# A change to a kernel

A Trainium2 kernel in raw Bass. Each change is traced through the code before it is run; then its result is given, and at the end why.

## The inputs

From the reference program:

~~~python
kernel_name = 'mk_dlrm_tower_d1_rec_r8_ef8a60'
~~~

The reference program's inputs, by name, type and shape:

~~~text
dense_ctx: float32 [2048, 16]
ids: int32 [2048, 32]
tbl_0: float32 [125000, 64]
tbl_1: float32 [12500, 64]
tbl_2: float32 [12500, 64]
tbl_3: float32 [1250, 64]
tbl_4: float32 [1250, 64]
tbl_5: float32 [125000, 64]
tbl_6: float32 [12500, 64]
tbl_7: float32 [12500, 64]
tbl_8: float32 [1000, 64]
tbl_9: float32 [125000, 64]
tbl_10: float32 [12500, 64]
tbl_11: float32 [12500, 64]
tbl_12: float32 [1000, 64]
tbl_13: float32 [1000, 64]
tbl_14: float32 [1250, 64]
tbl_15: float32 [12500, 64]
tbl_16: float32 [1000, 64]
tbl_17: float32 [12500, 64]
tbl_18: float32 [1250, 64]
tbl_19: float32 [1000, 64]
tbl_20: float32 [1000, 64]
tbl_21: float32 [1250, 64]
tbl_22: float32 [1000, 64]
tbl_23: float32 [1250, 64]
tbl_24: float32 [1000, 64]
tbl_25: float32 [1250, 64]
tbl_26: float32 [1000, 64]
tbl_27: float32 [1000, 64]
tbl_28: float32 [1000, 64]
tbl_29: float32 [1250, 64]
tbl_30: float32 [1250, 64]
tbl_31: float32 [1000, 64]
W_top1: float32 [512, 512]
b_top1: float32 [512]
W_top2: float32 [512, 256]
b_top2: float32 [256]
W_top3: float32 [256, 1]
L0_rec_kernel: float32 [64, 496, 64]
~~~

## The kernel

This version passes the check below. Lines that stand in the diff are not repeated here, as marked.

~~~python
from contextlib import ExitStack
import concourse.bass as bass
from concourse import mybir
F32 = mybir.dt.float32
F32R = mybir.dt.float32r
I32 = mybir.dt.int32
ALU = mybir.AluOpType
ACT = mybir.ActivationFunctionType
B, F, E = 2048, 32, 64
DENSE, H1, H2 = 16, 512, 256
P = 128
# ... lines 12 to 78 stand in the diff
        for r in range(P):
            column_tile, s, half = r // 32, r % 32 // 2, r % 2
            quad = kb * Z_QUADS + s
            if quad < QUADS:
                group = DUO[2 * quad + column_tile // 2][column_tile % 2]
                rows.append(field_pairs(group)[half])
            else:
                rows.append(dense)
                dense += 1
    return rows
def dlrm_tower(nc, ids, tables, pair_kernel, dense, w1, b1, w2, b2, w3, z_dram, out):
    with ExitStack() as ctx:
        def psum(name, shape):
            return ctx.enter_context(nc.psum_tensor(name, shape, F32))
        def sem(name):
            return ctx.enter_context(nc.semaphore(name))
        place = [-(-nc.sbuf_base // 32) * 32]
        def sb(name, shape, dt, at=place):
            width = 4
            for s in shape[1:]:
                width *= s
            t = nc.alloc_sbuf_tensor_at(name, shape, dt, offset=at[0])
# ... lines 101 to 114 stand in the diff
        idx = sb("idx", [P, TILES, F], I32)
        identity = sb("identity", [P, P], F32)
        selector = sb("selector", [P, 62], F32)
        w1_sb = sb("w1_sb", [P, 4, H1], F32, freed)
        w2_sb = sb("w2_sb", [P, 4, H2], F32, freed)
        w3_sb = sb("w3_sb", [P, 2], F32, freed)
        b1_sb = sb("b1_sb", [P, 4], F32, freed)
        b2_sb = sb("b2_sb", [P, 2], F32, freed)
        z_sb = sb("z_sb", [P, CHUNKS, Z_BANKS, N], F32, freed)
# ... lines 124 to 149 stand in the diff
        bank_copied = sem("bank_copied")
        bank_spilled = sem("bank_spilled")
        dense_placed = sem("dense_placed")
        weights_landed = sem("weights_landed")
        z_landed = [sem(f"z_landed{c}") for c in range(CHUNKS)]
        h1_ready = sem("h1_ready")
        h1_kept = sem("h1_kept")
        h2_ready = sem("h2_ready")
        h2_kept = sem("h2_kept")
        y_ready = sem("y_ready")
        y_kept = sem("y_kept")
        out_written = sem("out_written")
        SPILLED = (Z_BANKS - 1 + 4) * 16
        def loaded(p, lo, hi):
            stage = stage_of(p)[0]
            if stage < STAGES:
                return staged[stage][lo:hi, :]
# ... lines 167 to 175 stand in the diff
            nc.gpsimd.memset(identity[:], 0.0).then_inc(identity_cleared, 1)
            pool.wait_ge(identity_cleared, 1)
            nc.gpsimd.affine_select(out=identity[:], in_=identity[:], compare_op=ALU.not_equal, fill=1.0, base=0,
# ... lines 179 to 199 stand in the diff
        @block.sync
        def _(sp):
            for p in range(PIECES):
                stage, uses = stage_of(p)
                if uses > 1:
                    sp.wait_ge(kernel_split, p + 1 - (STAGES if p < EARLY else LATE_STAGES))
                for half in range(2):
                    sp.dma_start(loaded(p, half * E, half * E + E), pair_kernel[p]).then_inc(kernel_landed[stage], 16)
            for q in range(4):
                sp.dma_start(z_dram[Z_BANKS - 1, q * 32 + SUM_ROWS:q * 32 + 32, :],
                             dense[q * 4:q * 4 + 4, :]).then_inc(dense_placed, 16)
            def spill(c, kb):
                sp.wait_ge(bank_copied, c * Z_BANKS + kb + 1)
                if kb < Z_BANKS - 1:
                    sp.dma_start(z_dram[kb, :, bass.ds(c * N, N)], sums[:]).then_inc(bank_spilled, 16)
                else:
                    for q in range(4):
                        sp.dma_start(z_dram[kb, q * 32:q * 32 + SUM_ROWS, bass.ds(c * N, N)],
                                     sums[q * 32:q * 32 + SUM_ROWS, :]).then_inc(bank_spilled, 16)
            for kb in range(Z_BANKS - 1):
                spill(0, kb)
            with sp.Fori(1, CHUNKS) as c:
                spill(c - 1, Z_BANKS - 1)
                for kb in range(Z_BANKS - 1):
                    spill(c, kb)
            sp.wait_ge(duo_ready, (CHUNKS - 1) * DUOS + freed_duo)
            for dst, src in ((w1_sb, w1), (w2_sb, w2), (w3_sb, w3), (b1_sb, b1), (b2_sb, b2)):
                sp.dma_start(dst[:], src).then_inc(weights_landed, 16)
            sp.wait_ge(dense_placed, 4 * 16)
            for c in range(CHUNKS):
                if c == CHUNKS - 1:
                    spill(c, Z_BANKS - 1)
                sp.wait_ge(bank_spilled, (c + 1) * SPILLED)
                sp.dma_start(z_sb[:, c], z_dram[:, :, c * N:c * N + N].rearrange("k p n -> p k n")).then_inc(z_landed[c], 16)
            sp.wait_ge(y_kept, CHUNKS)
            sp.dma_start(out, y_sb[:]).then_inc(out_written, 16)
# ... lines 236 to 271 stand in the diff
                kb, s = quad // Z_QUADS, quad % Z_QUADS
                if s == 0 and not (first and kb < 2):
                    pe.wait_ge(bank_copied, c * Z_BANKS + kb - 1)
                for q in range(4):
                    last = nc.tensor.matmul(sum_ps[kb % 2][32 * q:32 * q + 32, :], selector[:, 30 - 2 * s:62 - 2 * s],
                                            products[:, (2 * quad + q // 2) % 4, q % 2, :],
                                            start=(s == 0), stop=(s == Z_QUADS - 1 or quad == QUADS - 1))
                last.then_inc(quad_summed, 1)
            def chunk(c, first):
                if first:
# ... lines 282 to 311 stand in the diff
            add_up(CHUNKS - 1, QUADS - 1, False)
            def layer1(c):
                pe.wait_ge(z_landed[c], 16)
                for n in range(4):
                    if c:
                        pe.wait_ge(h1_kept, (c - 1) * 4 + n + 1)
                    else:
                        pe.wait_ge(duo_multiplied, CHUNKS * DUOS)
                    for kb in range(4):
                        last = nc.tensor.matmul(y_ps[n // 2][:, n % 2, :], w1_sb[:, kb, n * P:n * P + P],
                                                z_sb[:, c, kb, :], start=(kb == 0), stop=(kb == 3))
                    last.then_inc(h1_ready, 1)
            def layer2(c):
                pe.wait_ge(h1_kept, 4 * c + 4)
                for n in range(2):
                    if c:
                        pe.wait_ge(h2_kept, (c - 1) * 2 + n + 1)
                    else:
                        pe.wait_ge(bank_copied, CHUNKS * Z_BANKS)
                    for kb in range(4):
                        last = nc.tensor.matmul(sum_ps[n][:], w2_sb[:, kb, n * P:n * P + P], h1_sb[:, c % 2, kb, :],
                                                start=(kb == 0), stop=(kb == 3))
                    last.then_inc(h2_ready, 1)
            def layer3(c):
                pe.wait_ge(h2_kept, 2 * c + 2)
                if c >= 2:
                    pe.wait_ge(y_kept, c - 1)
                for kb in range(2):
                    last = nc.tensor.matmul(turned[c % 2][0:1, :], w3_sb[:, kb:kb + 1], h2_sb[:, c % 2, kb, :],
                                            start=(kb == 0), stop=(kb == 1))
                last.then_inc(y_ready, 1)
            pe.wait_ge(weights_landed, 5 * 16)
            for step in range(CHUNKS + 2):
                if step < CHUNKS:
                    layer1(step)
                if 1 <= step <= CHUNKS:
                    layer2(step - 1)
                if step >= 2:
# ... lines 350 to 420 stand in the diff
                chunk(c, False)
            copy_bank(CHUNKS - 1, Z_BANKS - 1, False)
            def keep1(c):
                if c >= 2:
                    act.wait_ge(h2_ready, 2 * (c - 1))
                for n in range(4):
                    act.wait_ge(h1_ready, 4 * c + n + 1)
                    nc.scalar.activation(h1_sb[:, c % 2, n, :], y_ps[n // 2][:, n % 2, :], ACT.Relu,
                                         bias=b1_sb[:, n:n + 1]).then_inc(h1_kept, 1)
            def keep2(c):
                if c >= 2:
                    act.wait_ge(y_ready, c - 1)
                for n in range(2):
                    act.wait_ge(h2_ready, 2 * c + n + 1)
                    nc.scalar.activation(h2_sb[:, c % 2, n, :], sum_ps[n][:], ACT.Relu,
                                         bias=b2_sb[:, n:n + 1]).then_inc(h2_kept, 1)
            act.wait_ge(weights_landed, 5 * 16)
            for step in range(CHUNKS + 1):
                if step < CHUNKS:
                    keep1(step)
                if step >= 1:
# ... lines 442 to 460 stand in the diff
                dve.wait_ge(duo_ready, c * DUOS + d + 1)
                s0, s1 = (slot_of(g) for g in DUO[d])
                if s0 == s1:
                    for bank in range(2):
                        last = nc.vector.tensor_tensor(products[:, d % 4, bank, :], y_ps[d % 2][:, bank, :],
                                                       multiplier[:, s0, :], ALU.mult)
                else:
                    last = nc.vector.tensor_tensor(products[:, d % 4], y_ps[d % 2][:],
                                                   multiplier[:, s0:s1 + 1:s1 - s0, :], ALU.mult)
# ... lines 470 to 481 stand in the diff
                    elif d in NEXT_SPLIT:
                        with dve.If(c < CHUNKS - 1):
                            split(c + 1, NEXT_SPLIT[d])
# ... lines 485 to 493 stand in the diff
                chunk(c, False)
            for c in range(CHUNKS):
                dve.wait_ge(y_ready, c + 1)
                nc.vector.tensor_copy(y_sb[:, c * N:c * N + N], turned[c % 2][0:1, :]).then_inc(y_kept, 1)
def kernel(**inputs):
    import numpy as np
    import concourse.bacc as bacc
    from concourse.bass_utils import run_bass_kernel_spmd
    pair_number = {}
    for i in range(F):
# ... lines 504 to 514 stand in the diff
    b1 = np.ascontiguousarray(np.asarray(inputs["b_top1"]).reshape(4, P).T)
    b2 = np.ascontiguousarray(np.asarray(inputs["b_top2"]).reshape(2, P).T)
    dense = np.ascontiguousarray(np.asarray(inputs["dense_ctx"]).T)
    arrays = {"ids": ids, "pair_kernel": pair_kernel, "dense": dense, "w1": w1, "b1": b1, "w2": w2, "b2": b2, "w3": w3}
    for f in range(F):
        arrays[f"tbl_{f}"] = np.ascontiguousarray(inputs[f"tbl_{f}"])
    nc = bacc.Bacc("TRN2", target_bir_lowering=False, num_devices=1)
    ap = {n: nc.dram_tensor(n + "_dram", a.shape, mybir.dt.from_np(a.dtype), kind="ExternalInput").ap()
          for n, a in arrays.items()}
    z_dram = nc.dram_tensor("z_dram", (Z_BANKS, P, B), F32, kind="Internal").ap()
    out = nc.dram_tensor("out_dram", (1, B), F32, kind="ExternalOutput").ap()
    dlrm_tower(nc, ap["ids"], [ap[f"tbl_{f}"] for f in range(F)], ap["pair_kernel"], ap["dense"], ap["w1"], ap["b1"],
               ap["w2"], ap["b2"], ap["w3"], z_dram, out)
    r = run_bass_kernel_spmd(nc, [{n + "_dram": a for n, a in arrays.items()}], core_ids=[0])
    return r.results[0]["out_dram"].reshape(B, 1)
~~~

## The check

Each version is built for the chip and then run in the instruction-level simulator with its race detector on. The run must end, and the outputs must be finite and agree with the reference within bounds. A version can fail by a data race, a semaphore race, a deadlock, NaN or inf, wrong values, a read of memory that it has not written, or a refusal by the build. The simulator fills memory that was never written with NaN and refuses most reads of bytes that still belong to an earlier tile.

## Change 1, to the kernel above

~~~diff
--- before.py
+++ after.py
@@ -12,67 +12,97 @@
 N = 512
 CHUNKS = B // N
 TILES = N // P
-LEFT = F // 4
-X_SLOTS = F // 2 - 1
-L_SLOT = X_SLOTS
+PAIRS = F // 2
+X_SLOTS = PAIRS - 1
+AC_SLOT, AD_SLOT = X_SLOTS, X_SLOTS + 1
+FOURS = F // 4
+SLOTS = X_SLOTS + 2
 def group_list():
-    groups = []
-    for j in range(2, F):
-        if j % 4 == 3:
-            groups.append(("left", j, j // 4))
-        groups += [("pair", j, k) for k in range(j // 2)]
-    return groups
+    special = {m: [(4 * m + 1, AC_SLOT, m), (4 * m + 2, AD_SLOT, m)] for m in range(FOURS)}
+    groups = [(3, 0, None)] + special[0] + [(2, 2, None), (3, 2, None), (4, 0, None), (5, 0, None)]
+    for j in range(6, F):
+        if j % 4 == 2:
+            groups += [(j, k, None) for k in range(2)] + special[j // 4]
+            groups += [(j, k, None) for k in range(2, j // 2 - 1)]
+        else:
+            groups += [(j, k, None) for k in range(j // 2)]
+    kept = [(F - 5, k, None) for k in range(PAIRS - 3 - KEPT, PAIRS - 3)]
+    groups = [g for g in groups if g not in kept]
+    at = groups.index((F - 2, 0, None))
+    groups[at:at] = kept
+    soon = [(F - 1, k, None) for k in range(3)]
+    groups = [g for g in groups if g not in soon]
+    at = groups.index((F - 2, EARLY_LAST, None))
+    return groups[:at] + soon + groups[at:]
+KEPT = 9
+EARLY_LAST = 7
 def slot_of(group):
-    kind, _, k = group
-    return k if kind == "pair" else L_SLOT
+    return group[1]
 def field_pairs(group):
-    kind, j, k = group
-    if kind == "pair":
-        return (2 * k, j), (2 * k + 1, j)
-    return (4 * k, 4 * k + 1), (4 * k + 2, 4 * k + 3)
-def moving_fields(group):
-    kind, j, k = group
-    return (j,) if kind == "pair" else (4 * k + 1, 4 * k + 3)
+    j, s, m = group
+    if m is None:
+        return (2 * s, j), (2 * s + 1, j)
+    return (4 * m, j), (4 * m + (2 if s == AC_SLOT else 3), j)
 GROUPS = group_list()
 DUOS = len(GROUPS) // 2
 QUADS = len(GROUPS) // 4
 DUO = [sorted(GROUPS[2 * d:2 * d + 2], key=slot_of) for d in range(DUOS)]
-REGULAR = [g for g in GROUPS if g[0] == "pair"]
 Z_QUADS = P // 8
 Z_BANKS = -(-QUADS // Z_QUADS)
 SUM_ROWS = 2 * (QUADS - (Z_BANKS - 1) * Z_QUADS)
-LEFT_COLS = LEFT * 3 * E
 PIECE = 1024
-PIECES = len(GROUPS) * 2 * E // PIECE
+PIECE_GROUPS = PIECE // (2 * E)
+PIECES = len(GROUPS) // PIECE_GROUPS
 STAGES, LATE_STAGES = 4, 2
 EARLY = PIECES - STAGES
 BORROWED_SLOT = X_SLOTS - LATE_STAGES * PIECE // N
-FIRST_BORROWED_FIELD = 2 * BORROWED_SLOT
-ROWS_RING = 8
+ROW_RING = 4
 HALF_RING = 4
+def half_slots():
+    slots = {}
+    for j in range(1, F):
+        if j % 4 >= 2 and j < F - 2:
+            slots[j] = j % 4 - 2
+        elif j < 20:
+            slots[j] = 3 - j % 4
+        else:
+            slots[j] = 2 + j % 2
+    return slots
+HALF_SLOT = half_slots()
+def predecessor(j):
+    here = [i for i in range(1, j) if HALF_SLOT[i] == HALF_SLOT[j]]
+    if here:
+        return here[-1], 0
+    return [i for i in range(1, F) if HALF_SLOT[i] == HALF_SLOT[j]][-1], 1
 def stage_of(p):
     if p < EARLY:
         return p % STAGES, p // STAGES + 1
     return STAGES + (p - EARLY) % LATE_STAGES, (p - EARLY) // LATE_STAGES + 1
-def kernel_piece(group):
-    return 0 if group[0] == "left" else 1 + REGULAR.index(group) * 2 * E // PIECE
 def duos_where(test):
     return [d for d in range(DUOS) if any(test(g) for g in DUO[d])]
-FIRST_DUO = {j: duos_where(lambda g: j in (g[1],))[0] for j in range(2, F)}
-LAST_MOVING = {j: duos_where(lambda g: j in moving_fields(g))[-1] for j in range(1, F)}
-LAST_READ = {s: duos_where(lambda g: g[0] == "pair" and slot_of(g) == s)[-1] for s in range(X_SLOTS)}
-LEFT_DUO = {m: duos_where(lambda g: g[0] == "left" and g[2] == m)[0] for m in range(LEFT)}
-PIECES_BY = {j: min(PIECES, -(-PIECES * (j + 1) // (FIRST_BORROWED_FIELD - 2))) for j in range(F)}
-NEXT_TURN = {FIRST_DUO[F - 2]: 0, FIRST_DUO[F - 1]: 1, FIRST_DUO[F - 1] + 4: 2, FIRST_DUO[F - 1] + 6: 3}
-NEXT_SPLIT = {FIRST_DUO[F - 1] // 2 * 2 + 6: 1}
-def split_before():
+FIRST_DUO = {q: duos_where(lambda g: g[0] // 2 == q and g[2] is None)[0] for q in range(1, PAIRS)}
+FIRST_DUO[0] = 0
+FIRST_OF = {j: duos_where(lambda g: g[0] == j and g[1] >= 3 or g[0] == j < F - 1)[0] for j in range(1, F)}
+LAST_MOVING = {j: duos_where(lambda g: g[0] == j)[-1] for j in range(1, F)}
+LAST_READ = {s: duos_where(lambda g: slot_of(g) == s)[-1] for s in range(X_SLOTS)}
+SPECIAL_DUO = {m: duos_where(lambda g: g[2] == m)[-1] for m in range(FOURS)}
+PIECES_BY = {q: min(PIECES, -(-PIECES * (q + 1) // (BORROWED_SLOT - 1))) for q in range(PAIRS)}
+def split_schedule():
     at = {}
-    for j in range(4, F):
-        early, late = FIRST_DUO[j - 2] + 2, FIRST_DUO[j]
-        at[j] = min(early - 1, late) if j < 10 else early + early % 2 if early + early % 2 <= late else min(early, late)
+    for q in range(2, PAIRS):
+        first = FIRST_DUO[q]
+        places = [predecessor(2 * q + h) for h in range(2)]
+        free = max([LAST_MOVING[i] + 1 for i, last_chunk in places if not last_chunk] or [0])
+        even = free + 2 + free % 2
+        at[2 * q] = even if even < first else first - 1
+        at[2 * q + 1] = min(at[2 * q] + 2, first)
     return at
-SPLIT_BEFORE = split_before()
-COPY_BEFORE = {kb: DUO[2 * (Z_QUADS * (kb + 1) + 1)][-1][1] + 3 for kb in range(Z_BANKS - 1)}
+SPLIT_BEFORE = split_schedule()
+TURN_BEFORE = {q: 0 if q < 4 else max(FIRST_DUO[q - 2], SPLIT_BEFORE[2 * q - 3]) for q in range(2, PAIRS)}
+TURN_BEFORE[3] = 1
+NEXT_SPLIT = {LAST_MOVING[F - 2] + 2: 1, LAST_MOVING[F - 2] + 5: 2, LAST_MOVING[F - 2] + 6: 3}
+NEXT_TURN = {max(FIRST_DUO[PAIRS - 2], SPLIT_BEFORE[F - 3]): 0, SPLIT_BEFORE[F - 1]: 1, LAST_MOVING[F - 2] + 3: 2}
+COPY_BEFORE = {kb: DUO[2 * (Z_QUADS * (kb + 1) + 1)][-1][0] // 2 + 2 for kb in range(Z_BANKS - 1)}
 def z_rows():
     rows, dense = [], 0
     for kb in range(Z_BANKS):
@@ -101,14 +131,12 @@
             at[0] += -(-width // 32) * 32
             return t
         kernel_at = place[0]
-        k_left = sb("k_left", [P, LEFT, 3, E], F32R)
         freed = [place[0]]
-        k_reg = sb("k_reg", [P, len(REGULAR), 2 * E], F32R)
-        staged = [nc.alloc_sbuf_tensor_at(f"staged{i}", [P, PIECE], F32,
-                                          offset=freed[0] + (EARLY - 1 + i) * 4 * PIECE) for i in range(STAGES)]
-        multiplier = sb("multiplier", [P, X_SLOTS + 1, N], F32)
-        rows = sb("rows", [P, ROWS_RING, TILES, E], F32)
-        doubled = sb("doubled", [P, TILES, 2, E], F32)
+        kernel_sb = sb("kernel_sb", [P, len(GROUPS), 2 * E], F32R)
+        staged = [nc.alloc_sbuf_tensor_at(f"staged{i}", [P, PIECE], F32, offset=kernel_at + (EARLY + i) * 4 * PIECE)
+                  for i in range(STAGES)]
+        multiplier = sb("multiplier", [P, SLOTS, N], F32)
+        rows = sb("rows", [P, ROW_RING, TILES, 2, E], F32)
         halves = sb("halves", [P, HALF_RING, 2, N], F32R)
         products = sb("products", [P, 4, 2, N], F32)
         sums = sb("sums", [P, N], F32)
@@ -124,26 +152,25 @@
         h1_sb = sb("h1_sb", [P, 2, 4, N], F32, freed)
         h2_sb = sb("h2_sb", [P, 2, 2, N], F32, freed)
         y_sb = sb("y_sb", [1, B], F32, freed)
-        freed_groups = -(-(freed[0] - kernel_at - 4 * LEFT_COLS) // (4 * 2 * E))
-        freed_duo = FIRST_DUO[REGULAR[freed_groups][1] + 1]
+        freed_duo = -(-(freed[0] - kernel_at) // (4 * 2 * E * 2))
         y_ps = [psum(f"y_ps{i}", [P, 2, N]) for i in range(2)]
         sum_ps = [psum(f"sum_ps{i}", [P, N]) for i in range(2)]
         turned = [psum(f"turned{i}", [P, N]) for i in range(2)]
         ids_landed = sem("ids_landed")
-        rows_landed = [sem(f"rows_landed{i}") for i in range(ROWS_RING)]
-        rows_doubled = sem("rows_doubled")
+        rows_landed = [sem(f"rows_landed{i}") for i in range(ROW_RING)]
         pool_passed = sem("pool_passed")
         identity_cleared = sem("identity_cleared")
         identity_made = sem("identity_made")
         selector_cleared = sem("selector_cleared")
         selector_made = sem("selector_made")
-        zeros_made = sem("zeros_made")
         kernel_landed = [sem(f"kernel_landed{i}") for i in range(STAGES + LATE_STAGES)]
         kernel_high = sem("kernel_high")
         kernel_split = sem("kernel_split")
-        field_turned = sem("field_turned")
-        field_stored = sem("field_stored")
+        pair_turned = sem("pair_turned")
+        pair_stored = sem("pair_stored")
+        special_stored = sem("special_stored")
         field_split = sem("field_split")
+        field_ready = sem("field_ready")
         duo_ready = sem("duo_ready")
         duo_multiplied = sem("duo_multiplied")
         quad_summed = sem("quad_summed")
@@ -167,9 +194,7 @@
             at = BORROWED_SLOT + (stage - STAGES) * PIECE // N
             return multiplier[lo:hi, at:at + PIECE // N, :].rearrange("p s n -> p (s n)")
         def kept(p, lo, hi):
-            if p == 0:
-                return k_left[lo:hi, :, 0:3:2, :]
-            return k_reg[lo:hi, (p - 1) * 8:p * 8, :].rearrange("p g (b e) -> p g b e", e=E)
+            return kernel_sb[lo:hi, p * PIECE_GROUPS:(p + 1) * PIECE_GROUPS, :].rearrange("p g e -> p (g e)")
         block = ctx.enter_context(nc.Block())
         @block.gpsimd
         def _(pool):
@@ -179,21 +204,23 @@
                                     pattern=[[-1, P]], channel_multiplier=1).then_inc(identity_made, 1)
             def gather(c, first):
                 if not first:
-                    for s in range(ROWS_RING):
-                        pool.wait_ge(rows_landed[s], c * (F // ROWS_RING) * TILES * 16)
+                    for s in range(ROW_RING):
+                        pool.wait_ge(rows_landed[s], c * (PAIRS // ROW_RING) * 2 * TILES * 16)
                         pool.sem_inc(pool_passed, 1)
                 src = ids[:, 0] if first else ids[:, bass.ds(c, 1)].rearrange("p o t f -> p (o t) f")
                 pool.dma_start(idx[:], src).then_inc(ids_landed, 16)
                 pool.wait_ge(ids_landed, c * 16 + 16)
                 pool.sem_inc(pool_passed, 1)
-                for j in range(F):
-                    if not first or j >= ROWS_RING:
-                        pool.wait_ge(rows_doubled, c * F + (j - ROWS_RING + 1))
+                for q in range(PAIRS):
+                    if not first or q >= ROW_RING:
+                        pool.wait_ge(pair_turned, c * PAIRS + (q - ROW_RING + 1))
                         pool.sem_inc(pool_passed, 1)
-                    for t in range(TILES):
-                        pool.indirect_dma_start(rows[:, j % ROWS_RING, t, :], None, tables[j],
-                                                bass.IndirectOffsetOnAxis(ap=idx[:, t, j:j + 1], axis=0)
-                                                ).then_inc(rows_landed[j % ROWS_RING], 16)
+                    for h in range(2):
+                        j = 2 * q + h
+                        for t in range(TILES):
+                            pool.indirect_dma_start(rows[:, q % ROW_RING, t, h, :], None, tables[j],
+                                                    bass.IndirectOffsetOnAxis(ap=idx[:, t, j:j + 1], axis=0)
+                                                    ).then_inc(rows_landed[q % ROW_RING], 16)
             gather(0, True)
             with pool.Fori(1, CHUNKS) as c:
                 gather(c, False)
@@ -236,36 +263,24 @@
             sp.wait_ge(out_written, 16)
         @block.tensor
         def _(pe):
-            def turn(c, j, first):
-                pe.wait_ge(rows_doubled, c * F + j + 1)
-                if j == 2:
-                    pe.wait_ge(field_stored, c * F + 1)
-                elif j > 2:
-                    pe.wait_ge(field_split, c * (F - 1) + j - 2)
+            def turn(c, q, first):
+                pe.wait_ge(rows_landed[q % ROW_RING], (c * (PAIRS // ROW_RING) + q // ROW_RING + 1) * 2 * TILES * 16)
+                if q >= 2:
+                    pe.wait_ge(field_split, c * (F - 1) + 2 * q - 3)
                 elif not first:
-                    pe.wait_ge(field_split, c * (F - 1) + j - 1)
+                    pe.wait_ge(field_split, (c - 1) * (F - 1) + F - 3 + 2 * q)
                 for t in range(TILES):
-                    last = nc.tensor.transpose(turned[j % 2][:, t * P:(t + 1) * P],
-                                               doubled[:, t].rearrange("p d e -> p (d e)"),
-                                               identity[:])
-                last.then_inc(field_turned, 1)
+                    last = nc.tensor.transpose(turned[q % 2][:, t * P:(t + 1) * P],
+                                               rows[:, q % ROW_RING, t].rearrange("p h e -> p (h e)"), identity[:])
+                last.then_inc(pair_turned, 1)
             def bilinear(c, d, first):
                 if not first or d >= 2:
                     pe.wait_ge(duo_multiplied, c * DUOS + d - 1)
                 for bank, group in enumerate(DUO[d]):
-                    kind, j, k = group
-                    if kind == "pair":
-                        r = REGULAR.index(group)
-                        parts = [(k_reg[:, r, :], j)]
-                    else:
-                        blocks = k_left[:, k].rearrange("p b e -> p (b e)")
-                        parts = [(blocks[:, 0:2 * E], 4 * k + 1), (blocks[:, E:3 * E], 4 * k + 3)]
-                    for n, (stationary, field) in enumerate(parts):
-                        for half in range(2):
-                            last = nc.tensor.matmul(y_ps[d % 2][:, bank, :], stationary,
-                                                    halves[:, field % HALF_RING, half, :],
-                                                    start=(n == 0 and half == 0),
-                                                    stop=(n == len(parts) - 1 and half == 1))
+                    for half in range(2):
+                        last = nc.tensor.matmul(y_ps[d % 2][:, bank, :], kernel_sb[:, GROUPS.index(group), :],
+                                                halves[:, HALF_SLOT[group[0]], half, :],
+                                                start=(half == 0), stop=(half == 1))
                 last.then_inc(duo_ready, 1)
             def add_up(c, quad, first):
                 pe.wait_ge(duo_multiplied, c * DUOS + 2 * quad + 2)
@@ -282,30 +297,27 @@
                     pe.wait_ge(identity_made, 1)
                     turn(c, 0, first)
                     turn(c, 1, first)
-                    turn(c, 2, first)
-                    turn(c, 3, first)
-                    pe.wait_ge(zeros_made, 1)
-                    pe.wait_ge(selector_made, 2)
-                else:
-                    add_up(c - 1, QUADS - 1, False)
-                pieces = 0
+                pieces, fields = 0, 0
                 for d in range(DUOS):
                     if d in NEXT_TURN and first:
                         turn(c + 1, NEXT_TURN[d], False)
                     elif d in NEXT_TURN:
                         with pe.If(c < CHUNKS - 1):
                             turn(c + 1, NEXT_TURN[d], False)
-                    for j in range(2, F):
-                        if FIRST_DUO[j] == d:
-                            if j + 2 < F:
-                                turn(c, j + 2, first)
-                            pe.wait_ge(field_split, c * (F - 1) + j)
-                    if first and max(map(kernel_piece, DUO[d])) + 1 > pieces:
-                        pieces = max(map(kernel_piece, DUO[d])) + 1
+                    for q in range(2 if first else 3, PAIRS):
+                        if TURN_BEFORE[q] == d:
+                            turn(c, q, first)
+                    if max(g[0] for g in DUO[d]) > fields:
+                        fields = max(g[0] for g in DUO[d])
+                        pe.wait_ge(field_ready, c * (F - 1) + fields)
+                    if first and d * 2 // PIECE_GROUPS + 1 > pieces:
+                        pieces = d * 2 // PIECE_GROUPS + 1
                         pe.wait_ge(kernel_split, pieces)
                     bilinear(c, d, first)
                     if d % 2 and d > 2:
                         add_up(c, d // 2 - 1, first)
+                    elif d == 0 and not first:
+                        add_up(c - 1, QUADS - 1, False)
             chunk(0, True)
             with pe.Fori(1, CHUNKS) as c:
                 chunk(c, False)
@@ -350,71 +362,76 @@
                     layer3(step - 2)
         @block.scalar
         def _(act):
-            def as_groups(ap):
-                return ap.rearrange("p (g b e) -> p g b e", b=2, e=E)
             def kernel_piece_high(p):
                 stage, uses = stage_of(p)
                 act.wait_ge(kernel_landed[stage], uses * 32)
                 if p >= EARLY:
                     act.wait_ge(kernel_split, EARLY)
-                nc.scalar.activation(kept(p, 0, P), as_groups(loaded(p, 0, P)), ACT.Copy).then_inc(kernel_high, 1)
-            def double(c, j):
-                act.wait_ge(rows_landed[j % ROWS_RING], (c * (F // ROWS_RING) + j // ROWS_RING + 1) * TILES * 16)
-                if not isinstance(c, int) or j:
-                    act.wait_ge(field_turned, c * F + j)
-                nc.scalar.activation(doubled[:], rows[:, j % ROWS_RING].unsqueeze(2).broadcast_to([P, TILES, 2, E]),
-                                     ACT.Copy).then_inc(rows_doubled, 1)
-            def store(c, j, first):
-                act.wait_ge(field_turned, c * F + j + 1)
-                bank = turned[j % 2]
-                ops = []
-                if j:
-                    if j > HALF_RING:
-                        act.wait_ge(duo_ready, c * DUOS + LAST_MOVING[j - HALF_RING] + 1)
-                    elif not first:
-                        before = j + F - HALF_RING if j < HALF_RING else F - HALF_RING
-                        act.wait_ge(duo_ready, (c - 1) * DUOS + LAST_MOVING[before] + 1)
-                    last = nc.scalar.activation(halves[:, j % HALF_RING, 0, :], bank[:], ACT.Copy)
-                if j < 2 * X_SLOTS:
+                nc.scalar.activation(kept(p, 0, P), loaded(p, 0, P), ACT.Copy).then_inc(kernel_high, 1)
+            def copy(dst, src):
+                return nc.scalar.activation(dst, src, ACT.Copy)
+            def half(h):
+                return slice(h * E, h * E + E)
+            def store(c, q, first):
+                act.wait_ge(pair_turned, c * PAIRS + q + 1)
+                bank = turned[q % 2]
+                if q == X_SLOTS:
+                    special(c, q // 2, bank, first)
+                for h in range(2):
+                    j = 2 * q + h
+                    if j:
+                        before, last_chunk = predecessor(j)
+                        if not last_chunk:
+                            act.wait_ge(duo_ready, c * DUOS + LAST_MOVING[before] + 1)
+                        elif not first:
+                            act.wait_ge(duo_ready, (c - 1) * DUOS + LAST_MOVING[before] + 1)
+                        last = copy(halves[half(h), HALF_SLOT[j], 0, :], bank[half(h), :])
+                if q < X_SLOTS:
                     if not first:
-                        act.wait_ge(duo_multiplied, (c - 1) * DUOS + LAST_READ[j // 2] + 1)
-                    elif j == FIRST_BORROWED_FIELD:
+                        act.wait_ge(duo_multiplied, (c - 1) * DUOS + LAST_READ[q] + 1)
+                    elif q == BORROWED_SLOT:
                         act.wait_ge(kernel_split, PIECES)
-                    at = j % 2 * E
-                    last = nc.scalar.activation(multiplier[at:at + E, j // 2, :], bank[at:at + E, :], ACT.Copy)
-                if j % 4 == 2:
-                    m = j // 4
-                    if m:
-                        act.wait_ge(duo_multiplied, c * DUOS + LEFT_DUO[m - 1] + 1)
-                    elif not first:
-                        act.wait_ge(duo_multiplied, (c - 1) * DUOS + LEFT_DUO[LEFT - 1] + 1)
-                    act.wait_ge(field_stored, c * F + j - 1)
-                    nc.scalar.activation(multiplier[0:E, L_SLOT, :], multiplier[0:E, j // 2 - 1, :], ACT.Copy)
-                    last = nc.scalar.activation(multiplier[E:P, L_SLOT, :], bank[E:P, :], ACT.Copy)
-                last.then_inc(field_stored, 1)
+                    last = copy(multiplier[:, q, :], bank[:])
+                last.then_inc(pair_stored, 1)
+            def special(c, m, cd, first):
+                if m:
+                    act.wait_ge(duo_multiplied, c * DUOS + SPECIAL_DUO[m - 1] + 1)
+                elif not first:
+                    act.wait_ge(duo_multiplied, (c - 1) * DUOS + SPECIAL_DUO[FOURS - 1] + 1)
+                copy(multiplier[half(0), AC_SLOT:AD_SLOT + 1, :],
+                     multiplier[half(0), 2 * m, :].unsqueeze(1).broadcast_to([E, 2, N]))
+                copy(multiplier[half(1), AC_SLOT, :], cd[half(0), :])
+                copy(multiplier[half(1), AD_SLOT, :], cd[half(1), :]).then_inc(special_stored, 1)
+            def twin(c, q, first):
+                act.wait_ge(pair_stored, c * PAIRS + q + 1)
+                fields = [(h, 2 * q + h) for h in range(2) if 2 * q + h]
+                for h, j in fields:
+                    copy(halves[half(1 - h), HALF_SLOT[j], 0, :], halves[half(h), HALF_SLOT[j], 0, :].bitcast(F32))
+                if q % 2 and q < X_SLOTS:
+                    special(c, q // 2, multiplier[:, q, :], first)
+                for h, j in fields:
+                    act.wait_ge(field_split, c * (F - 1) + j)
+                    copy(halves[half(1 - h), HALF_SLOT[j], 1, :],
+                         halves[half(h), HALF_SLOT[j], 1, :].bitcast(F32)).then_inc(field_ready, 1)
             def copy_bank(c, kb, first):
                 act.wait_ge(quad_summed, c * QUADS + min(Z_QUADS * (kb + 1), QUADS))
                 if not first or kb:
                     act.wait_ge(bank_spilled, c * SPILLED + kb * 16)
                 nc.scalar.activation(sums[:], sum_ps[kb % 2][:], ACT.Copy).then_inc(bank_copied, 1)
             def chunk(c, first):
-                double(c, 0)
-                for j in range(F):
+                for q in range(PAIRS):
                     if first:
-                        for p in range(PIECES_BY[j - 1] if j else 0, PIECES_BY[j]):
+                        for p in range(PIECES_BY[q - 1] if q else 0, PIECES_BY[q]):
                             kernel_piece_high(p)
                     for kb in range(Z_BANKS - 1):
-                        if COPY_BEFORE[kb] == j:
+                        if COPY_BEFORE[kb] == q:
                             copy_bank(c, kb, first)
-                    if not first and j + 1 < F:
-                        double(c, j + 1)
-                    store(c, j, first)
-                    if first and j + 1 < F:
-                        double(c, j + 1)
-                    if j == 8 and not first:
+                    store(c, q, first)
+                    twin(c, q, first)
+                    if q == 2 and not first:
                         copy_bank(c - 1, Z_BANKS - 1, False)
                 for kb in range(Z_BANKS - 1):
-                    if COPY_BEFORE[kb] >= F:
+                    if COPY_BEFORE[kb] >= PAIRS:
                         copy_bank(c, kb, first)
             chunk(0, True)
             with act.Fori(1, CHUNKS) as c:
@@ -442,19 +459,19 @@
                     keep2(step - 1)
         @block.vector
         def _(dve):
-            nc.vector.memset(k_left[:, :, 1, :].bitcast(F32), 0.0).then_inc(zeros_made, 1)
             nc.vector.memset(selector[:], 0.0).then_inc(selector_cleared, 1)
             dve.wait_ge(selector_cleared, 1)
             nc.vector.memset(selector[0:E, 30:31], 1.0).then_inc(selector_made, 1)
             nc.vector.memset(selector[E:P, 31:32], 1.0).then_inc(selector_made, 1)
             def kernel_piece_low(p):
                 dve.wait_ge(kernel_high, p + 1)
-                nc.vector.tensor_tensor(kept(p, E, P), loaded(p, E, P).rearrange("p (g b e) -> p g b e", b=2, e=E),
-                                        kept(p, E, P).bitcast(F32), ALU.subtract).then_inc(kernel_split, 1)
+                nc.vector.tensor_tensor(kept(p, E, P), loaded(p, E, P), kept(p, E, P).bitcast(F32),
+                                        ALU.subtract).then_inc(kernel_split, 1)
             def split(c, j):
-                dve.wait_ge(field_stored, c * F + j + 1)
-                nc.vector.tensor_tensor(halves[:, j % HALF_RING, 1, :], turned[j % 2][:],
-                                        halves[:, j % HALF_RING, 0, :].bitcast(F32), ALU.subtract).then_inc(field_split, 1)
+                dve.wait_ge(pair_stored, c * PAIRS + j // 2 + 1)
+                at = slice(j % 2 * E, j % 2 * E + E)
+                nc.vector.tensor_tensor(halves[at, HALF_SLOT[j], 1, :], turned[j // 2 % 2][at, :],
+                                        halves[at, HALF_SLOT[j], 0, :].bitcast(F32), ALU.subtract).then_inc(field_split, 1)
             def multiply(c, d, first):
                 if not first or d >= 4:
                     dve.wait_ge(quad_summed, c * QUADS + d // 2 - 1)
@@ -470,12 +487,15 @@
                 last.then_inc(duo_multiplied, 1)
             def chunk(c, first):
                 def split_next(j):
-                    if first:
-                        for p in range(PIECES_BY[j - 1] if j > 1 else 0, PIECES_BY[j]):
+                    if first and (j % 2 == 0 or j == 1):
+                        q = j // 2
+                        for p in range(PIECES_BY[q - 1] if q else 0, PIECES_BY[q]):
                             kernel_piece_low(p)
                     split(c, j)
-                for j in range(1 if first else 2, 4):
-                    split_next(j)
+                if first:
+                    for j in range(1, 4):
+                        split_next(j)
+                pairs, fours = 0, 0
                 for d in range(DUOS):
                     if d in NEXT_SPLIT and first:
                         split(c + 1, NEXT_SPLIT[d])
@@ -485,9 +505,13 @@
                     for j in range(4, F):
                         if SPLIT_BEFORE[j] == d:
                             split_next(j)
-                    for j in range(2, F):
-                        if FIRST_DUO[j] == d:
-                            dve.wait_ge(field_stored, c * F + j)
+                    for _, s, m in DUO[d]:
+                        if m is None and s + 1 > pairs:
+                            pairs = s + 1
+                            dve.wait_ge(pair_stored, c * PAIRS + pairs)
+                        elif m is not None and m + 1 > fours:
+                            fours = m + 1
+                            dve.wait_ge(special_stored, c * FOURS + fours)
                     multiply(c, d, first)
             chunk(0, True)
             with dve.Fori(1, CHUNKS) as c:
@@ -504,11 +528,12 @@
         for j in range(i + 1, F):
             pair_number[i, j] = len(pair_number)
     ids = np.ascontiguousarray(np.asarray(inputs["ids"]).reshape(CHUNKS, TILES, P, F).transpose(2, 0, 1, 3))
-    order = [pair_number[p] for g in sorted(GROUPS, key=lambda g: g[0] != "left") for p in field_pairs(g)]
-    k = np.asarray(inputs["L0_rec_kernel"])[:, order, :].reshape(E, PIECES, PIECE)
+    by_pair = np.asarray(inputs["L0_rec_kernel"]).transpose(1, 0, 2)
+    k = np.stack([by_pair[pair_number[i, j]] if i < j else by_pair[pair_number[j, i]].T
+                  for g in GROUPS for i, j in field_pairs(g)], axis=1).reshape(E, PIECES, PIECE)
     pair_kernel = np.ascontiguousarray(k.transpose(1, 0, 2))
     pairs = len(pair_number)
-    w1_rows = [pair_number[r] if isinstance(r, tuple) else pairs + r for r in z_rows()]
+    w1_rows = [pair_number[min(r), max(r)] if isinstance(r, tuple) else pairs + r for r in z_rows()]
     w1 = np.ascontiguousarray(np.asarray(inputs["W_top1"])[w1_rows].reshape(4, P, H1).transpose(1, 0, 2))
     w2 = np.ascontiguousarray(np.asarray(inputs["W_top2"]).reshape(4, P, H2).transpose(1, 0, 2))
     w3 = np.ascontiguousarray(np.asarray(inputs["W_top3"]).reshape(2, P).T)
~~~

### Trace

1. The hunks in order.
 - Constants and schedule tables: 17 multiplier slots (`AC_SLOT` 15, `AD_SLOT` 16), a new group list, `HALF_SLOT`, `predecessor`, and the SPLIT, TURN and COPY tables.
 - Allocations: `kernel_sb` replaces `k_left`/`k_reg`, `doubled` goes, `rows` holds pairs, and `staged` and `freed_duo` are recomputed.
 - Semaphores: `pair_turned`, `pair_stored`, `special_stored`, `field_ready` come in; the doubled, stored and zeros ones go.
 - Pool: gathers per pair.
 - PE: one transpose group per pair, one stationary per group, waits on `field_ready`.
 - ACT: `store`, `special` and `twin` replace `double` and the old `store`.
 - DVE: `split` on 64 partitions, new waits before `multiply`.
 - Host: kernels are transposed where i > j; `w1_rows` uses min and max.

2. Group count. Regular groups number the sum of j//2 over 32 fields = 240. Eight fields with j%4==2 each drop one group (k = j//2-1), and 16 specials come in: 248. So DUOS = 124, QUADS = 62, PIECES = 31, EARLY = 27, BORROWED_SLOT = 11. For m=1 the specials are (4,5),(6,5),(4,6),(7,6). The dropped (4,6),(5,6) and the left pairs (4,5),(6,7) are all there. Every pair is covered once.

3. Space. Old kernel, multiplier, rows and doubled: 6144+122880+32768+8192+2048 = 172032 bytes. New: 126976+34816+8192 = 169984. This shrinks. `staged` covers pieces 27 to 30 of `kernel_sb`; pieces from 27 on are written only after `act.wait_ge(kernel_split, EARLY)`. Late stages lie in slots 11 to 14, and `store` of pair 11 waits `kernel_split` 31. PIECES_BY[9] = 31, so all pieces are scheduled before that store. Closed.

4. Operand contents. `store` puts field j in its own 64 partitions of `halves`, and `twin` copies it to the other 64 after `pair_stored`. The low part is written by DVE `split` and copied after `field_split` reaches c*31+j, then `field_ready` goes up. Increments come in field order, so PE's `field_ready` wait covers all lower fields. The high copy precedes the low one on ACT's FIFO. Is slot 2m stored before `special` reads it? `twin(q-1)` or `twin(q)` has waited on `pair_stored` past it. Closed.

5. Row ring. Each slot gets 8 gathers of 16, and PE waits `(c*4 + q//4 + 1)*128`, the full sum, which the Trainium skill's DMA page demands because intermediate values do not say which bytes landed. Pool refills after `pair_turned` of pair q-4. Closed.

6. Early schedule by hand. Group indices: 0 (3,0), 1 (1,AC), 2 (2,AD), 3 (2,2), 4 (3,2), 5 (4,0), 6 (5,0), then 7-10 for j=6.
 - Pair 2: field 5 sits in slot 2 after field 1, LAST_MOVING 0. Thus `store(2)` waits `duo_ready` 1; duo 0 needs only fields up to 3. It goes on.
 - Pair 3: fields 6 and 7 wait `duo_ready` 2 and 3. Duo 2 holds (3,2),(4,0) and needs `field_ready` 4, supplied by `twin(2)` after `split(4)` at d=1. DVE's `split(6)` at d=2 waits `pair_stored` 4; PE's duo 2 needs `duo_multiplied` 1 and, for `turn(0, 4)` ahead of it, `field_split` 5, which `split(5)` gives before `split(6)`. It goes on.
 - Pair 4: field 9 follows field 5, whose last use is group 9, duo 4. Field 8 first moves in duo 7. It goes on.

7. A middle trip. Pair 14: fields 28 and 29 follow 24 and 25. Field 25's last use is AC of m=6, placed after (26,0),(26,1). Counting on: j=14 begins at 45, j=20 at 95, j=22 at 115, j=24 at 138, j=26 at 162. So field 25 ends at group 164, duo 82, and `store(14)` waits `duo_ready` 83. Field 28 is first needed at group 180, duo 90. Room remains.

8. The last pair. After j=29 (groups 194-207) come the nine `kept` groups of field 27 at 208-216. Then (30,0) is 217, (30,1) 218, (29,AC,7) 219, (30,AD,7) 220. Does the slot of field 31 become free before field 30 is needed?
 - `HALF_SLOT`: 31 fails `j < F - 2`, fails `j < 20`, and gets `2 + j % 2` = 3. Field 29 gets 3 too. So `predecessor(31)` = (29, 0).
 - LAST_MOVING[29] = duo 109 (group 219), because `special` moves field 29 inside the j=30 run.
 - `store(0, 15)` therefore executes `act.wait_ge(duo_ready, c * DUOS + LAST_MOVING[before] + 1)` with value 110 for h=1, before `last.then_inc(pair_stored, 1)` and before `twin(15)`.

9. What `duo_ready` 110 needs. PE at d=108 holds groups 216 and 217, (27,12) and (30,0). `max(g[0] for g in DUO[d])` is 30, above 29, so PE runs `pe.wait_ge(field_ready, 30)`. The thirtieth increment comes from `twin(15)`, which ACT reaches only after `store(15)`. At that point `duo_ready` is at most 108. ACT waits for 110 and PE waits for field 30: a cycle.

10. Is there another source for either count? `field_ready` is raised only in `twin`, one per field, and fields 1 to 29 give 29. `duo_ready` is raised only by `bilinear`, in order. Neither can be met otherwise. No index slip changes this either: (30,0) precedes (29,AC,7) in the list, while field 30's release follows field 31's store.

11. A second arm of the same knot. For q=15, free = 110 and even = 112, which is not below first = 108, so SPLIT_BEFORE[30] = 107. DVE blocks in `split(30)` on `pair_stored` 16 before `multiply(107)`. PE's duo 109 wants `duo_multiplied` 108, which needs that multiply. So even without the `field_ready` wait, duo 109 could not run.

12. Remaining places. `copy_bank` for kb 0 and 1 comes before pairs 10 and 13, and wants quads 16 and 32, whose duos use fields up to 17 and 23. Bank 2 has COPY_BEFORE 16 and is copied after pair 15. No earlier block is seen. `turn` waits `2*q-3` splits, covering both readers of the bank. No unordered access appears before the stop.

13. Weighing. The cycle is met in chunk 0, on every schedule, with no data dependence. Races or value faults were not found ahead of it. The forecast is a hang with ACT at `duo_ready` 110, PE at `field_ready` 30 and DVE at `pair_stored` 16.

Verdict before the run: it deadlocks (chance of passing: 3 in 100).

### Result

The version deadlocked.

~~~text
DeadlockException: Deadlock detected!
simulate(): machine quiescent with 19 timeline(s) still parked — deadlock:
  core 0 I-1068: parked on SemWait { wait: SyncWait { sync_type: semaphore, id: 126, ant_name: Some("bank_copied"), wait_mode: sem_ge_imm, wait_value: Some(3), wait_reg: None }, receive_overhead_ns: 0 }
  core 0 I-2117: parked on SemWait { wait: SyncWait { sync_type: semaphore, id: 121, ant_name: Some("field_split"), wait_mode: sem_ge_imm, wait_value: Some(31), wait_reg: None }, receive_overhead_ns: 29 }
  core 0 I-4167: parked on SemWait { wait: SyncWait { sync_type: semaphore, id: 123, ant_name: Some("duo_ready"), wait_mode: sem_ge_imm, wait_value: Some(110), wait_reg: None }, receive_overhead_ns: 8 }
[cut]
~~~

## Trying a fix

Steps 8 and 9 found it: `duo_ready` 110 is ACT in `store(0, 15)`. PE stops slightly earlier at 108, likely in `turn(1, 1)` on `field_split` 31; `bank_copied` 3 is SP's `spill(0, 2)`. Group (29, AC, 7) must precede (30, 0); the message is cut.

~~~diff
--- before.py
+++ after.py
@@ -27,5 +27,5 @@
         else:
             groups += [(j, k, None) for k in range(j // 2)]
-    kept = [(F - 5, k, None) for k in range(PAIRS - 3 - KEPT, PAIRS - 3)]
+    kept = special[FOURS - 1][:1] + [(F - 5, k, None) for k in range(PAIRS - 3 - KEPT, PAIRS - 3)]
     groups = [g for g in groups if g not in kept]
     at = groups.index((F - 2, 0, None))
~~~

Group (29, AC, 7) moves to index 208, duo 104; `store(15)` then needs `duo_ready` 105. Field 30 starts at duo 109, with splits before 108 and 109. `special` supplies slot 15 before that store's `halves` waits, so `multiply(104)` can proceed. Counts and groups from index 220 on stay unchanged. Later chunks remain the risk, since the first run never reached them; their slot predecessors and bank waits close by hand, so a pass is likely. Chance of passing: 85 in 100.

The patched version passed the check.

The run confirms that chunk 0 gets past pair 15 and that later chunks end with no race and right values; the patched version was not run on a chip. The first run had in fact begun chunk 1, since PE stopped in `turn(1, 1)` with `turn(1, 0)` behind it; what it never reached was that chunk's stores and duos. The patch cures the fault and keeps the whole change. It gives up slack: `special` for m = 7 is needed by duo 104 instead of 109. "must precede (30, 0)" holds for this `HALF_SLOT` and per-pair store only.

## Why change 1 failed

The rule comes from the code: each wait's only increment lies behind another wait in the ring. ACT's `pair_stored` 16 lies behind `duo_ready` 110, PE's duo 109 lies behind `field_split` 31, and DVE's split of field 31 lies behind `split(30)`, which waits for `pair_stored` 16. Before the change `store` took one field at a time and `field_stored` rose per field, so for its slot of `halves` field 30 waited on field 26 alone and never on field 31's slot. A chip would hang too; the Trainium skill's page on debugging hangs lists unsatisfiable semaphore waits as a cause. Not run on a chip.

The trace in hindsight. The verdict was right. Steps 8 and 11 decided it.

Step 9, "PE runs `pe.wait_ge(field_ready, 30)`", and step 13, "PE at `field_ready` 30", are false. At d = 108 the `NEXT_TURN` branch comes first: `turn(1, 1)` waits `field_split` for 0 * 31 + 29 + 2 = 31, as printed. The `field_ready` wait lies behind it and is not reached.

Step 12, "fields up to 17 and 23", is false for the first: the sixteenth quad ends at group 63, which is field 16. Its "No earlier block is seen" also missed `turn(1, 1)`, where PE blocks before the wait that step 9 names.

Step 11's DVE arm fits the message, though `pair_stored` 16 is not among the printed lines. Step 12 clears races only before the stop; the patched version's pass shows none after it either.

To carry over. When a reordered work list also drives buffer reuse, compute for each slot the last use of the old occupant and the first use of every field released behind its replacement's store. The engine must be able to reach that last use without a wait on anything released behind the store. Run all the table-driven waits at that step, since an earlier prefetch wait may be where the engine stops.
